# A change to a kernel

A Trainium2 kernel in Tile for eight cores. Each change is traced through the code before it is run; then its result is given, and at the end why.

## The inputs

From the reference program:

~~~python
kernel_name = 'mk_xattn_seq_d2_seqx_r2_5af85a'
~~~

The reference program's inputs, by name, type and shape, before any split over the cores:

~~~text
x: bfloat16 [16, 256, 512]
ctx_1024: bfloat16 [16, 256, 512]
L0_xattn_ln1_g: bfloat16 [512]
L0_xattn_ln1_b: bfloat16 [512]
L0_xattn_ln2_g: bfloat16 [512]
L0_xattn_ln2_b: bfloat16 [512]
L0_xattn_ln3_g: bfloat16 [512]
L0_xattn_ln3_b: bfloat16 [512]
L0_xattn_a1_wq: bfloat16 [512, 512]
L0_xattn_a1_wk: bfloat16 [512, 512]
L0_xattn_a1_wv: bfloat16 [512, 512]
L0_xattn_a1_wo: bfloat16 [512, 512]
L0_xattn_a1_bo: bfloat16 [512]
L0_xattn_a2_wq: bfloat16 [512, 512]
L0_xattn_a2_wk: bfloat16 [512, 512]
L0_xattn_a2_wv: bfloat16 [512, 512]
L0_xattn_a2_wo: bfloat16 [512, 512]
L0_xattn_a2_bo: bfloat16 [512]
L0_xattn_ff_w1: bfloat16 [512, 4096]
L0_xattn_ff_b1: bfloat16 [4096]
L0_xattn_ff_w2: bfloat16 [2048, 512]
L0_xattn_ff_b2: bfloat16 [512]
L0_xattn_d_q1: bfloat16 [1]
L0_xattn_d_k1: bfloat16 [1]
L0_xattn_d_v1: bfloat16 [1]
L0_xattn_d_w1: bfloat16 [1]
L0_xattn_d_q2: bfloat16 [1]
L0_xattn_d_k2: bfloat16 [1]
L0_xattn_d_v2: bfloat16 [1]
L0_xattn_d_w2: bfloat16 [1]
L1_xattn_ln1_w: bfloat16 [512]
L1_xattn_ln1_b: bfloat16 [512]
L1_xattn_ln2_w: bfloat16 [512]
L1_xattn_ln2_b: bfloat16 [512]
L1_xattn_Wq: bfloat16 [512, 512]
L1_xattn_bq: bfloat16 [512]
L1_xattn_Wk: bfloat16 [512, 512]
L1_xattn_bk: bfloat16 [512]
L1_xattn_Wv: bfloat16 [512, 512]
L1_xattn_bv: bfloat16 [512]
~~~

## The kernel

This version passes the check below.

~~~python
import concourse.tile as tile
from concourse import mybir
from concourse.masks import make_identity
from concourse.kernels.custom_comms.mesh import tile_mesh_allgather_device
F32 = mybir.dt.float32
BF = mybir.dt.bfloat16
F16 = mybir.dt.float16
I8 = mybir.dt.int8
I32 = mybir.dt.int32
A = mybir.AluOpType
AF = mybir.ActivationFunctionType
AX = mybir.AxisListType
D = 512
N = 256
NB = 2
SCALE0 = 32 ** -0.5
MAGIC = 1024.0
def input_shard_spec():
    s = ("core_a", "core_b", "hbm")
    return {"x": (s, None, None), "ctx_1024": (s, None, None)}
def kernel(tc, ins, outs):
    nc = tc.nc
    I = {k.replace("L0_xattn_", "a_").replace("L1_xattn_", "l_"): v for k, v in ins.items()}
    out = outs[0]
    with (
        tc.sbuf_pool(name="const", bufs=1) as cp,
        tc.sbuf_pool(name="work", bufs=2) as wp,
        tc.sbuf_pool(name="soft", bufs=3) as sp,
        tc.psum_pool(name="psS", bufs=2) as psS,
        tc.psum_pool(name="psM", bufs=2) as psM,
        tc.psum_pool(name="psA", bufs=1) as psA,
        tc.psum_pool(name="psT", bufs=1) as psT,
    ):
        wpair = [cp.tile([128, 8, D], BF, name=f"wpair{i}") for i in range(4)]
        def load_w(name, slot):
            t = wpair[slot // 2][:, 4 * (slot % 2):4 * (slot % 2) + 4, :]
            nc.sync.dma_start(out=t, in_=I[name][:, :].rearrange("(k p) n -> p k n", p=128))
            return t
        def kpn(ap):
            return ap.rearrange("(k p) n -> p k n", p=128)
        def load_T(ap, slot):
            t = wpair[slot // 2][:, 4 * (slot % 2):4 * (slot % 2) + 4, :]
            nc.sync.dma_start_transpose(t, ap)
            return t
        x0 = [cp.tile([128, 2, D], BF, name=f"x0_{b}") for b in range(NB)]
        def load_x(b):
            nc.sync.dma_start(out=x0[b][:], in_=I["x"][b, :, :].rearrange("(t p) d -> p t d", p=128))
        early = ["a_ln1_g", "a_ln1_b"]
        rows = ["a_ln2_g", "a_ln2_b", "a_ln3_g", "a_ln3_b",
                "l_ln1_w", "l_ln1_b", "l_ln2_w", "l_ln2_b", "l_bq", "l_bk"]
        dn = ["a_d_q1", "a_d_k1", "a_d_v1", "a_d_w1", "a_d_q2", "a_d_k2", "a_d_v2", "a_d_w2"]
        prow0 = cp.tile([8, 128], BF, name="prow0")
        prow = cp.tile([72, 128], BF, name="prow")
        drow = cp.tile([1, 8], BF, name="drow")
        small = []
        for i, nme in enumerate(early):
            small.append((prow0[4 * i:4 * i + 4, :], I[nme][:].rearrange("(c p) -> c p", p=128)))
        for i, nme in enumerate(dn):
            small.append((drow[0:1, i:i + 1], I[nme][None, :]))
        bc = {}
        for nme in ("a_ff_b2", "l_bv"):
            bc[nme] = cp.tile([128, D], BF, name="bc_" + nme)
        for nme in ("a_a1_bo", "a_a2_bo"):
            bc[nme] = cp.tile([1, D], BF, name="br_" + nme)
            small.append((bc[nme][:], I[nme][None, :]))
        for i, nme in enumerate(rows):
            small.append((prow[4 * i:4 * i + 4, :], I[nme][:].rearrange("(c p) -> c p", p=128)))
        small.append((prow[40:72, :], I["a_ff_b1"][:].rearrange("(c p) -> c p", p=128)))
        for nme in ("a_ff_b2", "l_bv"):
            small.append((bc[nme][:], I[nme][None, :].to_broadcast([128, D])))
        small.reverse()
        def load_small(n):
            for _ in range(n):
                dst, src = small.pop()
                nc.sync.dma_start(out=dst, in_=src)
        ident = cp.tile([128, 128], BF, name="ident")
        make_identity(nc, ident[:])
        load_x(0)
        load_small(10)
        warm = psM.tile([128, 4, 128], F32, name="mm")
        for i in range(48):
            nc.tensor.matmul(warm[:, i % 4, :], ident[:], ident[:], start=True, stop=True)
        wq1 = load_w("a_a1_wq", 0)
        load_x(1)
        wk1 = load_w("a_a1_wk", 1)
        load_small(1)
        wv1 = load_w("a_a1_wv", 2)
        load_small(4)
        ctxT = load_T(I["ctx_1024"][:, :, :].rearrange("b n d -> (b n) d"), 7)
        load_small(2)
        wk2 = load_w("a_a2_wk", 4)
        load_small(2)
        wv2 = load_w("a_a2_wv", 5)
        load_small(2)
        wo1 = load_w("a_a1_wo", 3)
        load_small(2)
        wq2 = load_w("a_a2_wq", 6)
        load_small(len(small))
        def load_ctx(ctx0, b):
            nc.sync.dma_start(out=ctx0[b][:], in_=I["ctx_1024"][b, :, :].rearrange("(t p) d -> p t d", p=128))
        def load_w1(w1, c, k):
            nc.sync.dma_start(out=w1[k][:, c], in_=I["a_ff_w1"][128 * k:128 * k + 128, c])
        def load_w2(w2, i):
            nc.sync.dma_start(out=w2[i][:], in_=kpn(I["a_ff_w2"][512 * i:512 * i + 512, :]))
        def late_loads(wo2, w1, w2, wkL, wvL, ctx0):
            late = [lambda: load_ctx(ctx0, 0),
                    lambda: nc.sync.dma_start_transpose(wkL[:], I["l_Wk"][:, :]),
                    lambda: nc.sync.dma_start_transpose(wvL[:], I["l_Wv"][:, :]),
                    lambda: load_ctx(ctx0, 1),
                    lambda: nc.sync.dma_start(out=wo2[:], in_=kpn(I["a_a2_wo"][:, :]))]
            for half in range(2):
                for i in (1, 0):
                    c = slice(2048 * i + 1024 * half, 2048 * i + 1024 * half + 1024)
                    for kk in (0, 2):
                        late.append(lambda c=c, kk=kk: (load_w1(w1, c, kk), load_w1(w1, c, kk + 1)))
            for i in range(4):
                late.append(lambda i=i: load_w2(w2, i))
            return late
        ones1 = cp.tile([1, 128], BF, name="ones1")
        nc.vector.memset(ones1[:], 1.0)
        m1024 = cp.tile([128, 1], BF, name="m1024")
        nc.vector.memset(m1024[:], -MAGIC)
        mhalf = cp.tile([128, 2], F32, name="mhalf")
        nc.vector.memset(mhalf[:], -0.5)
        epsc = cp.tile([128, 2], F32, name="epsc")
        nc.vector.memset(epsc[:], 1e-5)
        pc0_ps = psT.tile([128, 8], BF, name="tp")
        nc.tensor.transpose(pc0_ps[:], prow0[:], ident[0:8, 0:8])
        pc0 = cp.tile([128, 8], F32, name="pc0")
        nc.vector.tensor_copy(pc0[:], pc0_ps[:])
        pc = cp.tile([128, 72], F32, name="pc")
        col = {nme: pc0[:, 4 * i:4 * i + 4] for i, nme in enumerate(early)}
        col.update({nme: pc[:, 4 * i:4 * i + 4] for i, nme in enumerate(rows)})
        b1 = pc[:, 40:72]
        def late_params():
            pc_ps = psT.tile([128, 72], BF, name="tp")
            nc.tensor.transpose(pc_ps[:], prow[:], ident[0:72, 0:72])
            nc.vector.tensor_copy(pc[:], pc_ps[:])
        dps = psM.tile([128, 8], F32, name="mm")
        nc.tensor.matmul(dps[:], ones1[:], drow[:], start=True, stop=True)
        dd = cp.tile([128, 8], F32, name="dd")
        nc.vector.tensor_copy(dd[:], dps[:])
        dinv = cp.tile([128, 8], F32, name="dinv")
        nc.vector.reciprocal(dinv[:], dd[:])
        sc = cp.tile([128, 2], F32, name="sc")
        nsc = cp.tile([128, 2], F32, name="nsc")
        dwv = cp.tile([128, 2], F32, name="dwv")
        for i in range(2):
            o = 4 * i
            nc.vector.tensor_scalar(sc[:, i:i + 1], dd[:, o:o + 1], dd[:, o + 1:o + 2], SCALE0, A.mult, A.mult)
            nc.vector.tensor_scalar(nsc[:, i:i + 1], sc[:, i:i + 1], -1.0, None, A.mult)
            nc.vector.tensor_scalar(dwv[:, i:i + 1], dd[:, o + 2:o + 3], dd[:, o + 3:o + 4], None, A.mult)
        fl = cp.tile([128, 8], F32, name="fl")
        for i in range(2):
            nc.vector.tensor_scalar(fl[:, 2 * i:2 * i + 1], sc[:, i:i + 1], nsc[:, i:i + 1], 32.0 * 128 * 128, A.max, A.mult)
            nc.vector.tensor_scalar(fl[:, 2 * i:2 * i + 1], fl[:, 2 * i:2 * i + 1], 60.0, None, A.is_le)
            nc.vector.tensor_scalar(fl[:, 2 * i + 1:2 * i + 2], dd[:, 4 * i + 3:4 * i + 4], 254.5, 1.0, A.mult, A.is_ge)
        nc.vector.tensor_tensor(fl[:, 4:6], fl[:, 0:2], fl[:, 2:4], A.mult)
        fi = cp.tile([128, 1], I32, name="fi")
        nc.vector.tensor_tensor(fi[:], fl[:, 4:5], fl[:, 5:6], A.mult)
        def sreg(name, ap):
            r = nc.scalar.alloc_register(name)
            nc.scalar.reg_load(r, ap.bitcast(I32))
            return r
        rsc = [sreg(f"rsc{i}", sc[0:1, i:i + 1]) for i in range(2)]
        def ln_T(xt, g, bb, name, hT=None, acts=()):
            st = wp.tile([128, 2, 6], F32, name="st")
            mv = wp.tile([128, 2, 2], F32, name="mv")
            rs = wp.tile([128, 2], F32, name="rs")
            for t in range(2):
                nc.vector.bn_stats(st[:, t, :], xt[:, t, :])
            for t in range(2):
                nc.vector.bn_aggr(mv[:, t, :], st[:, t, :])
            nc.gpsimd.tensor_tensor(rs[:], mv[:, :, 1], epsc[:], A.add)
            nc.gpsimd.tensor_tensor(rs[:], rs[:], mhalf[:], A.pow)
            hn = wp.tile([128, 2, D], BF, name="hn")
            for t in range(2):
                nc.vector.tensor_scalar(hn[:, t, :], xt[:, t, :], mv[:, t, 0:1], rs[:, t:t + 1], A.subtract, A.mult)
            ps = psT.tile([128, 4, N], BF, name="tp")
            if hT is None:
                hT = wp.tile([128, 4, N], BF, name=name, tag="hT", bufs=2)
            for c in range(4):
                for t in range(2):
                    nc.tensor.transpose(ps[:, c, t * 128:(t + 1) * 128], hn[:, t, c * 128:(c + 1) * 128], ident[:])
            for c in range(4):
                if c in acts:
                    nc.scalar.activation(hT[:, c, :], ps[:, c, :], AF.Identity, scale=g[:, c:c + 1], bias=bb[:, c:c + 1])
                else:
                    nc.vector.tensor_scalar(hT[:, c, :], ps[:, c, :], g[:, c:c + 1], bb[:, c:c + 1], A.mult, A.add)
            return hT
        def proj_T(hT, w, evac):
            for m2 in range(2):
                ps = psM.tile([128, 2, N], F32, name="mm")
                for mm in range(2):
                    m = 2 * m2 + mm
                    for k in range(4):
                        nc.tensor.matmul(ps[:, mm, :], w[:, k, m * 128:(m + 1) * 128], hT[:, k, :],
                                         start=(k == 0), stop=(k == 3))
                evac(m2, ps)
        def proj_N(hT, w, evac, ks=(0, 1, 2, 3), brow=None):
            for t in range(2):
                ps = psM.tile([128, D], F32, name="mm")
                for k in ks:
                    nc.tensor.matmul(ps[:], hT[:, k, t * 128:(t + 1) * 128], w[:, k, :],
                                     start=(k == ks[0]), stop=(k == ks[3] and brow is None))
                if brow is not None:
                    nc.tensor.matmul(ps[:], ones1[:], brow[:], start=False, stop=True)
                evac(t, ps)
        def quant_to(dst, dcol, eng, copy=nc.gpsimd):
            def f(i, ps):
                q8 = wp.tile([128, 512], I8, name="q8", bufs=4)
                src = ps[:] if len(ps.shape) == 2 else ps[:].rearrange("p a b -> p (a b)")
                if eng[i % len(eng)] == "v":
                    first_q[0] = nc.vector.tensor_scalar(q8[:], src, dinv[:, dcol:dcol + 1], None, A.mult)
                else:
                    nc.scalar.activation(q8[:], src, AF.Copy, scale=dinv[:, dcol:dcol + 1])
                copy.tensor_copy(dst(i), q8[:])
            return f
        last_copy = [None]
        first_q = [None]
        last_act = [None]
        def q_proj(hT, w, dcol, name, eng, copy=nc.gpsimd):
            qT = wp.tile([128, 4, N], BF, name=name, tag=name[0] + "T", bufs=3 if name[0] == "q" else 4)
            proj_T(hT, w, quant_to(lambda i: qT[:, 2 * i:2 * i + 2, :].rearrange("p a b -> p (a b)"), dcol, eng, copy))
            return qT
        def v_proj(hT, w, dcol, name, eng):
            v = wp.tile([128, 2, D], BF, name=name, tag="v", bufs=4)
            proj_N(hT, w, quant_to(lambda i: v[:, i, :], dcol, eng))
            cps = psA.tile([128, 4], F32, name="ao")
            for g in range(4):
                for kt in range(2):
                    nc.tensor.matmul(cps[:, g:g + 1], v[:, kt, g * 128:(g + 1) * 128], m1024[:],
                                     start=(kt == 0), stop=(kt == 1))
            cb = wp.tile([128, 4], F32, name=name + "cb")
            nc.vector.tensor_copy(cb[:], cps[:])
            return v, cb
        def attn0(aoT, qT, kT, v, cb, li, fast, late, hooks, warm_s=True):
            avs = []
            def av(g, PT):
                ao = psA.tile([128, N], F32, name="ao")
                for kt in range(2):
                    for h in range(4):
                        nc.tensor.matmul(ao[32 * h:32 * h + 32, :], v[:, kt, g * 128 + 32 * h:g * 128 + 32 * h + 32],
                                         PT[:, 2 * h + kt, :], start=(kt == 0), stop=(kt == 1),
                                         tile_position=(0, 32 * h))
                nc.vector.tensor_scalar(aoT[:, g, :], ao[:], cb[:, g:g + 1], dwv[:, li:li + 1], A.add, A.mult)
            for g in range(4):
                e = sp.tile([128, 2, 4, N], BF if fast else F16, name="e", bufs=3)
                sums = sp.tile([128, 2, 4], F32, name="sums")
                r = sp.tile([128, 2, 4], F32, name="r")
                for pr in range(2):
                    S = psS.tile([128, 2, 2, N], F32, name="S")
                    for _ in range(2 if warm_s else 0):
                        nc.tensor.matmul(S[:, 0, :, :], ident[:], wo1[:, 0, :], start=True, stop=True)
                    for qt in range(2):
                        for j in range(2):
                            ro = 32 * (2 * pr + j)
                            s_mm = nc.tensor.matmul(S[:, j, qt, :], qT[ro:ro + 32, g, qt * 128:(qt + 1) * 128],
                                             kT[ro:ro + 32, g, :], start=True, stop=True)
                    if not fast:
                        mx = sp.tile([128, 2, 2], F32, name="mx")
                        nm = sp.tile([128, 2, 2], F32, name="nm")
                        nc.vector.tensor_reduce(mx[:], S[:], AX.X, A.max)
                        nc.vector.tensor_scalar(nm[:], mx[:], nsc[:, li:li + 1], None, A.mult)
                    for j in range(2):
                        for qt in range(2):
                            h = 2 * pr + j
                            if fast:
                                last_act[0] = nc.scalar.activation(e[:, qt, h, :], S[:, j, qt, :], AF.Exp, scale=rsc[li],
                                                                   accum_out=sums[:, qt, h:h + 1])
                            else:
                                last_act[0] = nc.scalar.activation(e[:, qt, h, :], S[:, j, qt, :], AF.Exp, bias=nm[:, j, qt:qt + 1],
                                                     scale=sc[:, li:li + 1], accum_out=sums[:, qt, h:h + 1])
                nc.vector.tensor_scalar(r[:], sums[:], dd[:, 4 * li + 3:4 * li + 4], None, A.mult)
                nc.vector.reciprocal(r[:], r[:])
                P = sp.tile([128, 2, 4, N], F16, name="P", bufs=3)
                PT = sp.tile([128, 8, N], F16, name="PT", bufs=3)
                for qt in range(2):
                    for h in range(4):
                        eng = nc.gpsimd if h == 3 else nc.vector
                        eng.tensor_scalar(P[:, qt, h, :], e[:, qt, h, :], r[:, qt, h:h + 1], MAGIC, A.mult, A.add)
                    flat = P[:, qt, :, :].rearrange("p a b -> p (a b)")
                    if not fast:
                        nc.vector.tensor_scalar(flat, flat, MAGIC + 255.0, MAGIC, A.min, A.max)
                    tr = nc.sync.dma_start_transpose(PT[:, :, qt * 128:(qt + 1) * 128], flat)
                    if qt == 1:
                        with tc.issue_after(tr.ins):
                            for ld in late[g]:
                                ld()
                avs.append(lambda g=g, PT=PT: av(g, PT))
                with tc.issue_after(s_mm.ins):
                    for f in hooks[g] + avs[:len(avs) - 2]:
                        f()
                avs = avs[-2:]
            return avs
        def bias_res(xt, bname, xb):
            for t in range(2):
                nc.gpsimd.tensor_tensor(xb[:, t, :], xt[:, t, :], bc[bname][:], A.add)
            return xb
        def o_proj(aoT, wo, brow, x, x1):
            proj_N(aoT, wo, lambda t, ps: nc.vector.tensor_tensor(x1[:, t, :], ps[:], x[:, t, :], A.add), (3, 2, 1, 0), brow)
        def ffn_up(hT, name, w1, hooks, n, c0=0):
            per = 2048 // n
            tiles = [sp.tile([128, per, n], BF, name=f"{name}{i}", tag="eP"[name == "actb"], bufs=3) for i in range(16 // per)]
            act = [tiles[hc // per][:, hc % per, :] for hc in range(16)]
            m = 256 // n
            for hp in range(16 // m):
                ps = psM.tile([128, 2, m, n], F32, name="mm")
                for s in (1, 0):
                    for i in range(m):
                        for k in range(4):
                            o = s * 2048 + (hp * m + i) * 128
                            mm = nc.tensor.matmul(ps[:, s, i, :], w1[k][:, o:o + 128], hT[:, k, c0:c0 + n],
                                                  start=(k == 0), stop=(k == 3))
                gl = wp.tile([128, m, n], BF, name="gl", tag="q8", bufs=4)
                for i in range(m):
                    hc = hp * m + i
                    with tc.issue_after(last_act[0].ins):
                        ga = nc.scalar.activation(gl[:, i, :], ps[:, 1, i, :], AF.Gelu, bias=b1[:, 16 + hc:17 + hc])
                    nc.vector.scalar_tensor_tensor(act[hc], ps[:, 0, i, :], b1[:, hc:hc + 1], gl[:, i, :], A.add, A.mult)
                if hp in hooks:
                    with tc.issue_after(mm.ins):
                        hooks[hp]()
            last_act[0] = ga
            return act
        def ffn_down(act, x3, w2, ts=(0, 1), c0=0):
            for t in ts:
                ps = psM.tile([128, D], F32, name="mm")
                for hc in range(16):
                    nc.tensor.matmul(ps[:], act[hc][:, t * 128 - c0:(t + 1) * 128 - c0], w2[hc // 4][:, hc % 4, :],
                                     start=(hc == 0), stop=(hc == 15))
                nc.vector.tensor_tensor(x3[:, t, :], ps[:], x3[:, t, :], A.add)
        def k_L(hT, kT, wkL):
            def ev(i, ps):
                for mm in range(2):
                    m = 2 * i + mm
                    nc.scalar.activation(kT[:, m, :], ps[:, mm, :], AF.Identity, bias=col["l_bk"][:, m:m + 1])
            proj_T(hT, wkL, ev)
        def q_L(x, t, wqL, early=False):
            st = wp.tile([128, 6], F32, name="stL")
            mv = wp.tile([128, 2], F32, name="mvL")
            rs = wp.tile([128, 1], F32, name="rsL")
            nc.vector.bn_stats(st[:], x[:, t, :])
            nc.vector.bn_aggr(mv[:], st[:])
            nc.gpsimd.tensor_tensor(rs[:], mv[:, 1:2], epsc[:, 0:1], A.add)
            nc.gpsimd.tensor_tensor(rs[:], rs[:], mhalf[:, 0:1], A.pow)
            hn = wp.tile([128, D], BF, name="hnL", tag="hn")
            nc.vector.tensor_scalar(hn[:], x[:, t, :], mv[:, 0:1], rs[:], A.subtract, A.mult)
            ps = psT.tile([128, 4, 128], BF, name="tp") if early else psM.tile([128, 4, 128], BF, name="mm")
            for c in range(4):
                nc.tensor.transpose(ps[:, c, :], hn[:, c * 128:(c + 1) * 128], ident[:])
            hT = wp.tile([128, 4, 128], BF, name="hLT", tag="hT", bufs=2)
            g, bb = col["l_ln1_w"], col["l_ln1_b"]
            for c in range(4):
                nc.vector.tensor_scalar(hT[:, c, :], ps[:, c, :], g[:, c:c + 1], bb[:, c:c + 1], A.mult, A.add)
            nc.gpsimd.tensor_tensor(x[:, t, :], x[:, t, :], bc["l_bv"][:], A.add)
            qT = wp.tile([128, 4, 128], BF, name="qLT", tag="kT", bufs=4)
            pq = psA.tile([128, 4, 128], F32, name="ao") if early else psM.tile([128, 4, 128], F32, name="mm")
            for m in range(4):
                for k in range(4):
                    nc.tensor.matmul(pq[:, m, :], wqL[:, k, m * 128:(m + 1) * 128], hT[:, k, :],
                                     start=(k == 0), stop=(k == 3))
            for m in range(4):
                nc.scalar.activation(qT[:, m, :], pq[:, m, :], AF.Identity, bias=col["l_bq"][:, m:m + 1])
            return qT
        def v_L(hT, v, wvL):
            proj_N(hT, wvL, lambda t, ps: nc.scalar.activation(v[:, t, :], ps[:], AF.Copy))
            return v
        def attnL(qT, kT, v, x, t, mine, done, last=False):
            for cc in range(2):
                S = psS.tile([128, 2, 2, N], F32, name="S")
                for ci in range(2):
                    for j in range(2):
                        ro = 64 * j
                        nc.tensor.matmul(S[:, j, ci, :], qT[ro:ro + 64, 2 * cc + ci, :],
                                         kT[ro:ro + 64, 2 * cc + ci, :], start=True, stop=True)
                mx = sp.tile([128, 2, 2], F32, name="mx")
                nm = sp.tile([128, 2, 2], F32, name="nm")
                sums = sp.tile([128, 2, 2], F32, name="sumsL")
                r = sp.tile([128, 2, 2], F32, name="rL")
                nc.vector.tensor_reduce(mx[:], S[:], AX.X, A.max)
                nc.vector.tensor_scalar(nm[:], mx[:], -0.125, None, A.mult)
                e = sp.tile([128, 2, 2, N], BF, name="eL", tag="PT", bufs=3)
                for ci in range(2):
                    for j in range(2):
                        with tc.issue_after(last_act[0].ins):
                            last_exp = nc.scalar.activation(e[:, ci, j, :], S[:, j, ci, :], AF.Exp, bias=nm[:, j, ci:ci + 1],
                                                 scale=0.125, accum_out=sums[:, ci, j:j + 1])
                last_act[0] = last_exp
                tp = psT.tile([128, 4, 2, 128], BF, name="tp")
                for ci in range(2):
                    for j in range(2):
                        for kt in range(2):
                            nc.tensor.transpose(tp[:, 2 * ci + j, kt, :], e[:, ci, j, kt * 128:(kt + 1) * 128], ident[:])
                eT = sp.tile([128, 4, 2, 128], BF, name="eT", tag="e", bufs=3)
                for ci in range(2):
                    src = tp[:, 2 * ci:2 * ci + 2, :, :].rearrange("p a b c -> p (a b c)")
                    dst = eT[:, 2 * ci:2 * ci + 2, :, :].rearrange("p a b c -> p (a b c)")
                    if ci and last:
                        nc.vector.tensor_copy(dst, src)
                    else:
                        nc.scalar.activation(dst, src, AF.Copy)
                o = psA.tile([128, 4, 64], F32, name="ao")
                for hh in range(4):
                    for kt in range(2):
                        h = 4 * cc + hh
                        nc.tensor.matmul(o[:, hh, :], eT[:, hh, kt, :], v[:, kt, h * 64:(h + 1) * 64],
                                         start=(kt == 0), stop=(kt == 1))
                nc.vector.reciprocal(r[:], sums[:])
                for hh in range(4):
                    hs = slice(256 * cc + 64 * hh, 256 * cc + 64 * hh + 64)
                    nc.vector.scalar_tensor_tensor(mine[:, hs], o[:, hh, :], r[:, hh // 2, hh % 2:hh % 2 + 1],
                                                   x[:, t, hs], A.mult, A.add)
                done(cc)
        def pre1(hT, eng):
            qT = q_proj(hT, wq1, 0, "q1T", "v")
            kT = q_proj(hT, wk1, 1, "k1T", eng)
            v, cb = v_proj(hT, wv1, 2, "v1", eng)
            return qT, kT, v, cb
        def ln1(b):
            return ln_T(x0[b], col["a_ln1_g"], col["a_ln1_b"], "h1T", h3[b])
        def kv2(b):
            hT = ctxT[:, :, b * N:(b + 1) * N]
            kT = q_proj(hT, wk2, 5, "k2T", "va")
            v, cb = v_proj(hT, wv2, 6, "v2", "va")
            k2[b] = (kT, v, cb)
        def kvL(b, wkL, wvL, ctx0):
            hT = ln_T(ctx0[b], col["l_ln2_w"], col["l_ln2_b"], "hcT")
            k_L(hT, kl[b][0], wkL)
            v_L(hT, kl[b][1], wvL)
        a1 = [None] * 2
        p1 = [None] * 2
        k2 = [None] * 2
        kl = [(cp.tile([128, 4, N], BF, name=f"kLT{b}"), cp.tile([128, 2, D], BF, name=f"vL{b}")) for b in range(NB)]
        q2 = [None] * 2
        x1 = [None] * 2
        a2 = [None] * 2
        x2 = [cp.tile([128, 2, D], F32, name=f"x2_{b}") for b in range(NB)]
        def post1(b):
            x1[b] = wp.tile([128, 2, D], F32, name="x1")
            o_proj(a1[b], wo1, bc["a_a1_bo"], x0[b], x1[b])
            hT = ln_T(x1[b], col["a_ln2_g"], col["a_ln2_b"], "h2T", acts=(1, 3))
            q2[b] = q_proj(hT, wq2, 4, "q2T", "va", copy=nc.vector)
        def post2(b, wo2):
            o_proj(a2[b], wo2, bc["a_a2_bo"], x1[b], x2[b])
            ln_T(x2[b], col["a_ln3_g"], col["a_ln3_b"], "h3T", h3[b], acts=(1, 3))
        h3 = [cp.tile([128, 4, N], BF, name=f"h3T{b}") for b in range(NB)]
        h1 = ln1(0)
        flag = nc.values_load(fi[0:1, 0:1], min_val=0, max_val=1)
        def gather(b, t, mine, every, cols):
            tile_mesh_allgather_device(tc, every, mine, "R p f -> S p R f", replica_groups=[list(range(8))])
            nc.sync.dma_start(
                out=out[:, :, :].rearrange("(r b) (t p) d -> p r (b t) d", r=8, t=2)[:, :, 2 * b + t, cols],
                in_=every)
        def lastL(b, t, qT):
            mine = wp.tile([128, D], BF, name=f"mine{b}{t}", tag="x1")
            i = 2 * b + t
            if i < 3:
                every = cp.tile([128, 8, D], BF, name=f"every{i}", tag=f"big{i}")[:]
                attnL(qT, *kl[b], x2[b], t, mine,
                      lambda cc: gather(b, t, mine[:], every, slice(0, D)) if cc else None)
            else:
                every = [cp.tile([128, 8, 256], BF, name=f"every{i}{cc}", tag=("big3", "wkL")[cc])[:] for cc in range(2)]
                attnL(qT, *kl[b], x2[b], t, mine,
                      lambda cc: gather(b, t, mine[:, 256 * cc:256 * cc + 256], every[cc], slice(256 * cc, 256 * cc + 256)), True)
        def arm(fast):
            wo2 = cp.tile([128, 4, D], BF, name="wo2")
            w1 = [cp.tile([128, 4096], BF, name=f"w1_{i}", tag=f"big{i}") for i in range(4)]
            w2 = [cp.tile([128, 4, D], BF, name=f"w2_{i}") for i in range(4)]
            wkL = cp.tile([128, 4, D], BF, name="wkL")
            wvL = cp.tile([128, 4, D], BF, name="wvL")
            ctx0 = [cp.tile([128, 2, D], BF, name=f"ctx_{b}") for b in range(NB)]
            rest = late_loads(wo2, w1, w2, wkL, wvL, ctx0)
            none = [[], [], [], []]
            def new_ao(a, b):
                a[b] = wp.tile([128, 4, N], BF, name="aoT")
                return a[b]
            p1[0] = pre1(h1, "a")
            q_done = first_q[0]
            av = attn0(new_ao(a1, 0), *p1[0], 0, fast, none, none, warm_s=False)
            with tc.issue_after(q_done.ins):
                h11 = ln1(1)
            p1[1] = pre1(h11, "v")
            late_params()
            av = attn0(new_ao(a1, 1), *p1[1], 0, fast, [[], rest[0:1], rest[1:2], rest[2:3]], [[av[0], lambda: kv2(0)], [av[1], lambda: post1(0)], [], []])
            av = attn0(new_ao(a2, 0), q2[0], *k2[0], 1, fast, [rest[4:5], rest[5:6], rest[6:7], rest[7:8]], [[av[0], lambda: kv2(1)], [av[1], lambda: post1(1)], [], []])
            av = attn0(new_ao(a2, 1), q2[1], *k2[1], 1, fast, [rest[8:9], rest[3:4], [], rest[9:]], [[av[0], lambda: kvL(0, wkL, wvL, ctx0)], [av[1], lambda: post2(0, wo2)], [], []])
            act = ffn_up(h3[0], "acta", w1, {1: av[0], 3: av[1], 5: lambda: post2(1, wo2)}, N)
            kvL(1, wkL, wvL, ctx0)
            wqL = cp.tile([128, 4, D], BF, name="wqL", tag="wo2")
            nc.sync.dma_start_transpose(wqL[:], I["l_Wq"][:, :])
            bias_res(x2[0], "a_ff_b2", x2[0])
            ffn_down(act, x2[0], w2)
            bias_res(x2[1], "a_ff_b2", x2[1])
            qL = [None] * 4
            def q_(b, t, early=True):
                qL[2 * b + t] = q_L(x2[b], t, wqL, early)
            act = ffn_up(h3[1], "actb", w1, {8: lambda: q_(0, 0), 11: lambda: q_(0, 1)}, N)
            lastL(0, 0, qL[0])
            lastL(0, 1, qL[1])
            ffn_down(act, x2[1], w2)
            for t in range(2):
                q_(1, t, False)
            for t in range(2):
                lastL(1, t, qL[2 + t])
        with tc.If(flag == 1) as cmp:
            arm(True)
        with cmp.Else():
            arm(False)
~~~

## The check

Each version is built for the chip and then run in the instruction-level simulator with its race detector on. The run must end, and the outputs must be finite and agree with the reference within bounds. A version can fail by a data race, a semaphore race, a deadlock, NaN or inf, wrong values, a read of memory that it has not written, or a refusal by the build. The simulator fills memory that was never written with NaN and refuses most reads of bytes that still belong to an earlier tile. Tile gives a tile its slot at its first write; tiles of one tag take their slots in the order in which the code first writes them, while other ready work may be reordered; a deadlock over slots is found when the kernel is built. The race detector takes semaphore waits and drains, with what follows from them, as order. Queue order serves between TensorE's matmuls and transposes, except in the row-tile case below; on another engine it does not order a compute instruction's write after an earlier compute instruction's read, whatever the distance. It also counts as data races, when nothing orders them, two engines on one PSUM bank and 32-partition quadrant, reads included; two matmuls from different row tiles of one tiling mode into one bank and quadrant; and two Pool instructions in which different Q7 cores both read or both write the same 16 partitions, the cores being counted from each operand's start partition. A wait on an engine's compute instruction covers its earlier compute instructions. Most reads of SBUF or PSUM bytes last written under another tensor's name are refused, padding included.

## Change 1, to the kernel above

~~~diff
--- before.py
+++ after.py
@@ -220,10 +220,10 @@
         first_q = [None]
         last_act = [None]
         def q_proj(hT, w, dcol, name, eng, copy=nc.gpsimd):
-            qT = wp.tile([128, 4, N], BF, name=name, tag=name[0] + "T", bufs=3 if name[0] == "q" else 4)
+            qT = wp.tile([128, 4, N], BF, name=name, tag=name[0] + "T", bufs=2 if name[0] == "q" else 4)
             proj_T(hT, w, quant_to(lambda i: qT[:, 2 * i:2 * i + 2, :].rearrange("p a b -> p (a b)"), dcol, eng, copy))
             return qT
-        def v_proj(hT, w, dcol, name, eng):
+        def v_proj(hT, w, dcol, name, eng, li):
             v = wp.tile([128, 2, D], BF, name=name, tag="v", bufs=4)
             proj_N(hT, w, quant_to(lambda i: v[:, i, :], dcol, eng))
             cps = psA.tile([128, 4], F32, name="ao")
@@ -232,73 +232,104 @@
                     nc.tensor.matmul(cps[:, g:g + 1], v[:, kt, g * 128:(g + 1) * 128], m1024[:],
                                      start=(kt == 0), stop=(kt == 1))
             cb = wp.tile([128, 4], F32, name=name + "cb")
-            nc.vector.tensor_copy(cb[:], cps[:])
+            nc.vector.tensor_scalar(cb[:], cps[:], dwv[:, li:li + 1], None, A.mult)
             return v, cb
-        def attn0(aoT, qT, kT, v, cb, li, fast, late, hooks, warm_s=True):
-            avs = []
-            def av(g, PT):
-                ao = psA.tile([128, N], F32, name="ao")
-                for kt in range(2):
-                    for h in range(4):
-                        nc.tensor.matmul(ao[32 * h:32 * h + 32, :], v[:, kt, g * 128 + 32 * h:g * 128 + 32 * h + 32],
-                                         PT[:, 2 * h + kt, :], start=(kt == 0), stop=(kt == 1),
-                                         tile_position=(0, 32 * h))
-                nc.vector.tensor_scalar(aoT[:, g, :], ao[:], cb[:, g:g + 1], dwv[:, li:li + 1], A.add, A.mult)
-            for g in range(4):
-                e = sp.tile([128, 2, 4, N], BF if fast else F16, name="e", bufs=3)
-                sums = sp.tile([128, 2, 4], F32, name="sums")
-                r = sp.tile([128, 2, 4], F32, name="r")
-                for pr in range(2):
-                    S = psS.tile([128, 2, 2, N], F32, name="S")
-                    for _ in range(2 if warm_s else 0):
-                        nc.tensor.matmul(S[:, 0, :, :], ident[:], wo1[:, 0, :], start=True, stop=True)
-                    for qt in range(2):
-                        for j in range(2):
-                            ro = 32 * (2 * pr + j)
-                            s_mm = nc.tensor.matmul(S[:, j, qt, :], qT[ro:ro + 32, g, qt * 128:(qt + 1) * 128],
-                                             kT[ro:ro + 32, g, :], start=True, stop=True)
-                    if not fast:
-                        mx = sp.tile([128, 2, 2], F32, name="mx")
-                        nm = sp.tile([128, 2, 2], F32, name="nm")
-                        nc.vector.tensor_reduce(mx[:], S[:], AX.X, A.max)
-                        nc.vector.tensor_scalar(nm[:], mx[:], nsc[:, li:li + 1], None, A.mult)
+        def attn0(i, qT, kT, aoT, vcb, li, fast, late, hooks, warm):
+            gp = i % 2
+            e = sp.tile([128, 2, 4, N], BF if fast else F16, name="e", bufs=3)
+            sums = sp.tile([128, 2, 4], F32, name="sums")
+            r = sp.tile([128, 2, 4], F32, name="r")
+            for pr in range(2):
+                S = psS.tile([128, 2, 2, N], F32, name="S")
+                for _ in range(warm):
+                    nc.tensor.matmul(S[:, 0, :, :], ident[:], wo1[:, 0, :], start=True, stop=True)
+                for gi in range(2):
                     for j in range(2):
-                        for qt in range(2):
-                            h = 2 * pr + j
-                            if fast:
-                                last_act[0] = nc.scalar.activation(e[:, qt, h, :], S[:, j, qt, :], AF.Exp, scale=rsc[li],
-                                                                   accum_out=sums[:, qt, h:h + 1])
-                            else:
-                                last_act[0] = nc.scalar.activation(e[:, qt, h, :], S[:, j, qt, :], AF.Exp, bias=nm[:, j, qt:qt + 1],
-                                                     scale=sc[:, li:li + 1], accum_out=sums[:, qt, h:h + 1])
-                nc.vector.tensor_scalar(r[:], sums[:], dd[:, 4 * li + 3:4 * li + 4], None, A.mult)
-                nc.vector.reciprocal(r[:], r[:])
-                P = sp.tile([128, 2, 4, N], F16, name="P", bufs=3)
-                PT = sp.tile([128, 8, N], F16, name="PT", bufs=3)
-                for qt in range(2):
-                    for h in range(4):
-                        eng = nc.gpsimd if h == 3 else nc.vector
-                        eng.tensor_scalar(P[:, qt, h, :], e[:, qt, h, :], r[:, qt, h:h + 1], MAGIC, A.mult, A.add)
-                    flat = P[:, qt, :, :].rearrange("p a b -> p (a b)")
-                    if not fast:
-                        nc.vector.tensor_scalar(flat, flat, MAGIC + 255.0, MAGIC, A.min, A.max)
-                    tr = nc.sync.dma_start_transpose(PT[:, :, qt * 128:(qt + 1) * 128], flat)
-                    if qt == 1:
-                        with tc.issue_after(tr.ins):
-                            for ld in late[g]:
-                                ld()
-                avs.append(lambda g=g, PT=PT: av(g, PT))
-                with tc.issue_after(s_mm.ins):
-                    for f in hooks[g] + avs[:len(avs) - 2]:
-                        f()
-                avs = avs[-2:]
-            return avs
+                        ro = 32 * (2 * pr + j)
+                        s_mm = nc.tensor.matmul(S[:, j, gi, :], qT[ro:ro + 32, 2 * gp + gi, :],
+                                                kT[ro:ro + 32, 2 * gp + gi, :], start=True, stop=True)
+                if not fast:
+                    mx = sp.tile([128, 2, 2], F32, name="mx")
+                    nm = sp.tile([128, 2, 2], F32, name="nm")
+                    nc.vector.tensor_reduce(mx[:], S[:], AX.X, A.max)
+                    nc.vector.tensor_scalar(nm[:], mx[:], nsc[:, li:li + 1], None, A.mult)
+                for j in range(2):
+                    for gi in range(2):
+                        h = 2 * pr + j
+                        if fast:
+                            last_act[0] = nc.scalar.activation(e[:, gi, h, :], S[:, j, gi, :], AF.Exp, scale=rsc[li],
+                                                               accum_out=sums[:, gi, h:h + 1])
+                        else:
+                            last_act[0] = nc.scalar.activation(e[:, gi, h, :], S[:, j, gi, :], AF.Exp, bias=nm[:, j, gi:gi + 1],
+                                                               scale=sc[:, li:li + 1], accum_out=sums[:, gi, h:h + 1])
+            nc.vector.tensor_scalar(r[:], sums[:], dd[:, 4 * li + 3:4 * li + 4], None, A.mult)
+            nc.vector.reciprocal(r[:], r[:])
+            P = sp.tile([128, 2, 4, N], F16, name="P", bufs=3)
+            PT = sp.tile([128, 2, 8, 128], F16, name="PT", bufs=3)
+            for gi in range(2):
+                for h in range(4):
+                    eng = nc.gpsimd if h == 3 else nc.vector
+                    eng.tensor_scalar(P[:, gi, h, :], e[:, gi, h, :], r[:, gi, h:h + 1], MAGIC, A.mult, A.add)
+                flat = P[:, gi, :, :].rearrange("p a b -> p (a b)")
+                if not fast:
+                    nc.vector.tensor_scalar(flat, flat, MAGIC + 255.0, MAGIC, A.min, A.max)
+                tr = nc.sync.dma_start_transpose(PT[:, gi, :, :], flat)
+            with tc.issue_after(tr.ins):
+                for ld in late:
+                    ld()
+            def av():
+                v, cb = vcb()
+                ao = psA.tile([128, 2, 128], F32, name="ao")
+                for gi in range(2):
+                    g = 2 * gp + gi
+                    for kt in range(2):
+                        for h in range(4):
+                            nc.tensor.matmul(ao[32 * h:32 * h + 32, gi, :], v[:, kt, g * 128 + 32 * h:g * 128 + 32 * h + 32],
+                                             PT[:, gi, 2 * h + kt, :], start=(kt == 0), stop=(kt == 1),
+                                             tile_position=(0, 32 * h))
+                nc.vector.scalar_tensor_tensor(aoT[:, 2 * gp:2 * gp + 2, :], ao[:], dwv[:, li:li + 1],
+                                               cb[:, 2 * gp:2 * gp + 2].unsqueeze(2).to_broadcast([128, 2, 128]), A.mult, A.add)
+            avs[i] = av
+            with tc.issue_after(s_mm.ins):
+                for f in hooks:
+                    f()
+        avs = [None] * 16
+        def o_tile(aoT, wo, brow, x, x1, t):
+            ps = psM.tile([128, D], F32, name="mm")
+            for k in (3, 2, 1, 0):
+                nc.tensor.matmul(ps[:], aoT[:, k, :], wo[:, k, :], start=(k == 3), stop=False)
+            nc.tensor.matmul(ps[:], ones1[:], brow[:], start=False, stop=True)
+            nc.vector.tensor_tensor(x1[:, t, :], ps[:], x[:, t, :], A.add)
+            st = wp.tile([128, 6], F32, name="stL")
+            mv = wp.tile([128, 2], F32, name="mvL")
+            rs = wp.tile([128, 1], F32, name="rsL")
+            nc.vector.bn_stats(st[:], x1[:, t, :])
+            nc.vector.bn_aggr(mv[:], st[:])
+            nc.gpsimd.tensor_tensor(rs[:], mv[:, 1:2], epsc[:, 0:1], A.add)
+            nc.gpsimd.tensor_tensor(rs[:], rs[:], mhalf[:, 0:1], A.pow)
+            hn = wp.tile([128, D], BF, name="hnt", tag="hn")
+            nc.vector.tensor_scalar(hn[:], x1[:, t, :], mv[:, 0:1], rs[:], A.subtract, A.mult)
+            return hn
+        def t_tile(hn, hT, g, bb):
+            ps = psT.tile([128, 4, 128], BF, name="tp")
+            for c in range(4):
+                nc.tensor.transpose(ps[:, c, :], hn[:, c * 128:(c + 1) * 128], ident[:])
+            for c in range(4):
+                if c % 2:
+                    nc.scalar.activation(hT[:, c, :], ps[:, c, :], AF.Identity, scale=g[:, c:c + 1], bias=bb[:, c:c + 1])
+                else:
+                    nc.vector.tensor_scalar(hT[:, c, :], ps[:, c, :], g[:, c:c + 1], bb[:, c:c + 1], A.mult, A.add)
+        def q2_tile(hT, qT):
+            ps = psM.tile([128, 4, 128], F32, name="mm")
+            for m in range(4):
+                for k in range(4):
+                    nc.tensor.matmul(ps[:, m, :], wq2[:, k, m * 128:(m + 1) * 128], hT[:, k, :],
+                                     start=(k == 0), stop=(k == 3))
+            quant_to(lambda i: qT[:].rearrange("p a b -> p (a b)"), 4, "v", copy=nc.vector)(0, ps)
         def bias_res(xt, bname, xb):
             for t in range(2):
                 nc.gpsimd.tensor_tensor(xb[:, t, :], xt[:, t, :], bc[bname][:], A.add)
             return xb
-        def o_proj(aoT, wo, brow, x, x1):
-            proj_N(aoT, wo, lambda t, ps: nc.vector.tensor_tensor(x1[:, t, :], ps[:], x[:, t, :], A.add), (3, 2, 1, 0), brow)
         def ffn_up(hT, name, w1, hooks, n, c0=0):
             per = 2048 // n
             tiles = [sp.tile([128, per, n], BF, name=f"{name}{i}", tag="eP"[name == "actb"], bufs=3) for i in range(16 // per)]
@@ -412,38 +443,14 @@
                     nc.vector.scalar_tensor_tensor(mine[:, hs], o[:, hh, :], r[:, hh // 2, hh % 2:hh % 2 + 1],
                                                    x[:, t, hs], A.mult, A.add)
                 done(cc)
-        def pre1(hT, eng):
-            qT = q_proj(hT, wq1, 0, "q1T", "v")
-            kT = q_proj(hT, wk1, 1, "k1T", eng)
-            v, cb = v_proj(hT, wv1, 2, "v1", eng)
-            return qT, kT, v, cb
         def ln1(b):
             return ln_T(x0[b], col["a_ln1_g"], col["a_ln1_b"], "h1T", h3[b])
-        def kv2(b):
-            hT = ctxT[:, :, b * N:(b + 1) * N]
-            kT = q_proj(hT, wk2, 5, "k2T", "va")
-            v, cb = v_proj(hT, wv2, 6, "v2", "va")
-            k2[b] = (kT, v, cb)
         def kvL(b, wkL, wvL, ctx0):
             hT = ln_T(ctx0[b], col["l_ln2_w"], col["l_ln2_b"], "hcT")
             k_L(hT, kl[b][0], wkL)
             v_L(hT, kl[b][1], wvL)
-        a1 = [None] * 2
-        p1 = [None] * 2
-        k2 = [None] * 2
         kl = [(cp.tile([128, 4, N], BF, name=f"kLT{b}"), cp.tile([128, 2, D], BF, name=f"vL{b}")) for b in range(NB)]
-        q2 = [None] * 2
-        x1 = [None] * 2
-        a2 = [None] * 2
         x2 = [cp.tile([128, 2, D], F32, name=f"x2_{b}") for b in range(NB)]
-        def post1(b):
-            x1[b] = wp.tile([128, 2, D], F32, name="x1")
-            o_proj(a1[b], wo1, bc["a_a1_bo"], x0[b], x1[b])
-            hT = ln_T(x1[b], col["a_ln2_g"], col["a_ln2_b"], "h2T", acts=(1, 3))
-            q2[b] = q_proj(hT, wq2, 4, "q2T", "va", copy=nc.vector)
-        def post2(b, wo2):
-            o_proj(a2[b], wo2, bc["a_a2_bo"], x1[b], x2[b])
-            ln_T(x2[b], col["a_ln3_g"], col["a_ln3_b"], "h3T", h3[b], acts=(1, 3))
         h3 = [cp.tile([128, 4, N], BF, name=f"h3T{b}") for b in range(NB)]
         h1 = ln1(0)
         flag = nc.values_load(fi[0:1, 0:1], min_val=0, max_val=1)
@@ -471,21 +478,79 @@
             wvL = cp.tile([128, 4, D], BF, name="wvL")
             ctx0 = [cp.tile([128, 2, D], BF, name=f"ctx_{b}") for b in range(NB)]
             rest = late_loads(wo2, w1, w2, wkL, wvL, ctx0)
-            none = [[], [], [], []]
-            def new_ao(a, b):
-                a[b] = wp.tile([128, 4, N], BF, name="aoT")
-                return a[b]
-            p1[0] = pre1(h1, "a")
+            h1T = [h1, None]
+            q, kv, qs, aoT, hn, x1 = {}, {}, {}, {}, {}, {}
+            def ln_1():
+                with tc.issue_after(q_done.ins):
+                    h1T[1] = ln1(1)
+            def q1(b, eng="v"):
+                q[b] = q_proj(h1T[b], wq1, 0, "q1T", eng)
+            def k1(b, eng="v"):
+                kv[0, b, 0] = q_proj(h1T[b], wk1, 1, "k1T", eng)
+            def v1(b, eng="v"):
+                kv[0, b, 1] = v_proj(h1T[b], wv1, 2, "v1", eng, 0)
+            def k2(b):
+                kv[1, b, 0] = q_proj(ctxT[:, :, b * N:(b + 1) * N], wk2, 5, "k2T", "va")
+            def v2(b):
+                kv[1, b, 1] = v_proj(ctxT[:, :, b * N:(b + 1) * N], wv2, 6, "v2", "va", 1)
+            def o1(u):
+                b, t = divmod(u, 2)
+                if t == 0:
+                    x1[b] = wp.tile([128, 2, D], F32, name="x1")
+                hn[u] = o_tile(aoT[u], wo1, bc["a_a1_bo"], x0[b], x1[b], t)
+            def t1(u):
+                hn[u, 1] = wp.tile([128, 4, 128], BF, name="h2T")
+                t_tile(hn[u], hn[u, 1], col["a_ln2_g"], col["a_ln2_b"])
+            def q2(u):
+                qs[u] = wp.tile([128, 4, 128], BF, name="q2u")
+                q2_tile(hn[u, 1], qs[u])
+            def o2(u):
+                b, t = divmod(u, 2)
+                hn[u] = o_tile(aoT[4 + u], wo2, bc["a_a2_bo"], x1[b], x2[b], t)
+            def t2(u):
+                b, t = divmod(u, 2)
+                t_tile(hn[u], h3[b][:, :, 128 * t:128 * t + 128], col["a_ln3_g"], col["a_ln3_b"])
+            def av(i):
+                avs[i]()
+            hcT = [None]
+            def lnc():
+                hcT[0] = ln_T(ctx0[0], col["l_ln2_w"], col["l_ln2_b"], "hcT")
+            hooks = {
+                0: [(ln_1,), (v1, 0)],
+                1: [(q1, 1)],
+                2: [(k1, 1), (late_params,)],
+                3: [(av, 0), (v1, 1)],
+                4: [(av, 1), (o1, 0)],
+                5: [(av, 2), (k2, 0), (t1, 0)],
+                6: [(av, 3), (q2, 0), (o1, 1)],
+                7: [(av, 4), (v2, 0), (t1, 1)],
+                8: [(av, 5), (q2, 1), (o1, 2)],
+                9: [(av, 6), (k2, 1), (t1, 2)],
+                10: [(av, 7), (q2, 2), (o1, 3)],
+                11: [(av, 8), (v2, 1), (t1, 3)],
+                12: [(av, 9), (q2, 3), (o2, 0)],
+                13: [(av, 10), (lnc,), (t2, 0)],
+                14: [(av, 11), (lambda: k_L(hcT[0], kl[0][0], wkL),), (o2, 1)],
+                15: [(av, 12), (t2, 1), (lambda: v_L(hcT[0], kl[0][1], wvL),)],
+            }
+            late = {1: rest[4:5], 2: rest[0:1], 3: rest[1:2], 4: rest[2:3], 5: rest[5:6], 6: rest[6:7], 7: rest[7:8],
+                    8: rest[8:9], 9: rest[9:10], 10: rest[10:11], 11: rest[11:12], 12: rest[12:13], 13: rest[3:4], 15: rest[13:]}
+            q1(0)
             q_done = first_q[0]
-            av = attn0(new_ao(a1, 0), *p1[0], 0, fast, none, none, warm_s=False)
-            with tc.issue_after(q_done.ins):
-                h11 = ln1(1)
-            p1[1] = pre1(h11, "v")
-            late_params()
-            av = attn0(new_ao(a1, 1), *p1[1], 0, fast, [[], rest[0:1], rest[1:2], rest[2:3]], [[av[0], lambda: kv2(0)], [av[1], lambda: post1(0)], [], []])
-            av = attn0(new_ao(a2, 0), q2[0], *k2[0], 1, fast, [rest[4:5], rest[5:6], rest[6:7], rest[7:8]], [[av[0], lambda: kv2(1)], [av[1], lambda: post1(1)], [], []])
-            av = attn0(new_ao(a2, 1), q2[1], *k2[1], 1, fast, [rest[8:9], rest[3:4], [], rest[9:]], [[av[0], lambda: kvL(0, wkL, wvL, ctx0)], [av[1], lambda: post2(0, wo2)], [], []])
-            act = ffn_up(h3[0], "acta", w1, {1: av[0], 3: av[1], 5: lambda: post2(1, wo2)}, N)
+            k1(0, "a")
+            for i in range(16):
+                u = i // 2
+                li, b, t = u // 4, u // 2 % 2, u % 2
+                if i % 2 == 0:
+                    aoT[u] = wp.tile([128, 4, 128], BF, name="aoT", bufs=4)
+                qT = qs[u - 4] if li else q[b][:, :, 128 * t:128 * t + 128]
+                attn0(i, qT, kv[li, b, 0], aoT[u], lambda li=li, b=b: kv[li, b, 1], li, fast, late.get(i, []),
+                      [lambda f=f: f[0](*f[1:]) for f in hooks[i]], 0)
+            act = ffn_up(h3[0], "acta", w1, {
+                0: lambda: (av(13), o2(2)),
+                2: lambda: (av(14), t2(2)),
+                4: lambda: (av(15), o2(3)),
+                7: lambda: t2(3)}, N)
             kvL(1, wkL, wvL, ctx0)
             wqL = cp.tile([128, 4, D], BF, name="wqL", tag="wo2")
             nc.sync.dma_start_transpose(wqL[:], I["l_Wq"][:, :])
~~~

### Trace

1. The hunks in order.
   - `q_proj`: tag `qT` goes from 3 slots to 2. `v_proj` gains `li`, and `cb` becomes `cps*dwv`.
   - `attn0`: one call now covers one 128-query tile and two head groups. PT becomes `[128, 2, 8, 128]`, ao `[128, 2, 128]`, and av moves into `avs[i]`.
   - New `o_tile`, `t_tile` and `q2_tile` use tags `hn`, `stL`, `mvL`, `rsL`, `tp`, `mm` and `q8`. `o_proj`, `pre1`, `kv2`, `post1` and `post2` go.
   - `arm`: new dictionaries of hooks and late loads; new tags `h2T` and `q2u` (default 2 slots); `aoT` becomes `[128, 4, 128]` with `bufs=4`; warm is 0.

2. Algebra of `cb`. Old: `(ao + cb)*dwv`. New: `ao*dwv + cps*dwv`, the same value. The offset 1024·Σv may be near 1e6 in integer units, so fp32 rounding costs around 0.1 unit against a result of hundreds that is rounded to BF anyway. Values hold.

3. Operands of the new `scalar_tensor_tensor`: in0 is `ao[:]` in PSUM, in1 is `cb[...]` in SBUF with a stride-0 last dim, and the output is SBUF. That is one PSUM tensor input, which VectorE allows. All three shapes are `[128,2,128]`.

4. Indices. For i=0, gp=0 and g is 0 and 1; S reads `qT[ro:ro+32, 2*gp+gi, :]`, M=128, against 256 keys. The flat P row has 1024 elements, chunk `2h+kt`, transposed into `PT[:, gi, :, :]`; av reads `PT[:, gi, 2 * h + kt, :]`. They agree. For i=15, u=7 and t=1, so `qs[3]` and `aoT[7]` are used, and gp=1 gives g=2,3.

5. PSUM. S puts j in separate banks, so row tiles 32(2pr+j) of one tile do not share a bank. ao fits one bank (1 KiB); the gi=0 groups end at kt=1 before gi=1 sets start, and the four h lie in different quadrants, so clearing bits hurts no open group. `t_tile` alternates ScalarE and VectorE on one `tp` bank; Tile serializes same-bank accesses of two engines within one tile. Bank totals: psS 4, psM 2, psA 1, psT 1, which is 8.

6. Are dictionary values set before use? q[1] at hook 1 and kv[0,1,0] at hook 2, before attn0(4). kv[1,0,0] at hook 5 and qs[0] at hook 6, before attn0(8). qs[1] at hook 8 before attn0(10); kv[1,1,0] at hook 9 and qs[2] at hook 10 before attn0(12); qs[3] at hook 12 before attn0(14). `vcb()` runs late: av(4) at hook 7 after v1(1) at hook 3, av(8) at hook 11 after v2(0) at hook 7, av(12) at hook 15 after v2(1) at hook 11. o1(0) at hook 4 follows av(0) and av(1); o2(3) follows av(15) in ffn_up hook 4. Every reader has its writer.

7. Does PT with 3 slots deadlock? PT[3] is written in attn0(3), but PT[0] is freed by av(0), traced in hook 3 after it. av(0) needs the ao slot (freed once v1(0)'s cb is written), PT[0], v, and a PE edge behind `s_mm` of i=3. That S needs slots freed by the Exps of i=2, and those write e[2], which has the third of the three `e` slots and waits for no earlier e. None needs PT[3]. The blocked transposes hold only SP, and av(0) can be placed first. Middle trip i=9: PT[9] waits for av(6), first in hook 9; the earlier ao user, av(5), is free. Last, i=15 waits for av(12) in hook 15. No cycle appears.

8. Other slots. aoT[4] (av(8), hook 11) reuses aoT[0], done at o1(0). qs[2] at hook 10 reuses qs[0], last read in attn0(9). kT has four users, then qLT. hn at hook 12 (o2(0)) and hook 13 (lnc) are two live, and t2(0) frees one. x1 has two, then `mine`. `ln_1` nests `issue_after` inside `issue_after`; the edges point backwards, to earlier instructions.

9. Space. Changed: qT −2048 B; aoT 4×1024 against 2×2048, unchanged; h2T +2048; q2u +2048. Net +2048 B per partition. The total stands close to the limit, so it is added up.
   - const: wpair 32768, x0 4096, prow0/prow/drow 528, bc 4096, ident 256, ones1/m1024/mhalf/epsc 274, pc0 through fi 444, kl 8192, x2 8192, h3 4096, wo2 4096, w1 32768, w2 16384, wkL and wvL 8192, ctx 4096. Sum 128478.
   - work: st/mv/rs 144, hn 4096, hT 4096, q8 2048, qT 4096, kT 8192, v 8192, the two cb 64, aoT 4096, x1 8192, h2T 2048, q2u 2048, stL/mvL/rsL 72. Sum 47384.
   - soft: e, P and PT 12288 each, sums and r 192, mx and nm 96, sumsL and rL 96. Sum 37248.
   - Total 213110 B.

10. The Trainium skill's SBUF page gives 224 KiB active less 16 KiB of descriptor scratch on trn2, about 208 KiB, or 212992 B. 213110 exceeds that by 118 B. Tiles are padded to 32 bytes per partition, so m1024, rs, mvL, rsL, fi and the like add several hundred bytes more. The old total, 211062 B plus that padding, stays under 212992, consistent with the version that passes.

11. Can any of it be shared away? The three pools are open together in one `with`; each tag holds its bufs at the size of its largest tile. `wqL` already shares `wo2`, `every` shares `big` and `wkL`, `acta` shares `e`, `eL` shares `PT`, `mine` shares `x1`. `h2T` and `q2u` carry no shared tag: their default tag is their own name. Nothing closes the gap.

12. Weighing. The dataflow, banks and slot order trace clean; the longer PT distance and the nested `issue_after` are lesser risks. The space sum overruns on every schedule, and the pool layout is settled at build, ahead of any run. The doubt is that the usable limit is stated only approximately and the excess is small. The forecast is that the build refuses the kernel for lack of SBUF.

Verdict before the run: the build refuses it (chance of passing: 36 in 100).

### Result

The version was refused by the build.

~~~text
ValueError: Not enough space for pool "soft" with 36.5625 kb per partition, max_allocated=0 in MemoryType.SB. There was 35.625 kb per partition left
Pool allocated at kernel.py:34
~~~

## Trying a fix

Steps 9 and 10 found this overrun, charging 2048 B each to `h2T` and `q2u`. The message puts pool "soft" at 36.5625 kb against 35.625 kb left, so 0.9375 kb, or 960 B, is missing. Step 11 missed that `h2T` can join tag `hT`, idle until hook 13.

~~~diff
--- before.py
+++ after.py
@@ -500,5 +500,5 @@
                 hn[u] = o_tile(aoT[u], wo1, bc["a_a1_bo"], x0[b], x1[b], t)
             def t1(u):
-                hn[u, 1] = wp.tile([128, 4, 128], BF, name="h2T")
+                hn[u, 1] = wp.tile([128, 4, 128], BF, name="h2T", tag="hT", bufs=2)
                 t_tile(hn[u], hn[u, 1], col["a_ln2_g"], col["a_ln2_b"])
             def q2(u):
~~~

Dropping the own `h2T` slots frees 2048 B against 960 B missing, leaving 1088 B. In tag `hT` the four `h2T` tiles are written at hooks 5, 7, 9 and 11 and read by `q2` one hook later, so `lnc` at hook 13 and `kvL(1)` find released slots. What remains is a fault that the space refusal hid, such as the longer PT lag, where `av(0)` is traced after the writes of the fourth PT, or the broadcast operand `cb`. Chance of passing: 73 in 100.

The patched version passed the check.

The run confirms that the printed sizes now fit and that no build-time deadlock or race follows; the patched version was not run on a chip. For the check it cures the fault, since the space is really saved. It gives up separate slots: the first `hcT` write now waits for the third `h2T` tile's last read. By the code `q2u` could join tag `qT` instead, which no run tested.

## Why change 1 failed

One tag shares its slots at the size of its largest tile, and a tile without a `tag` takes its own name as its tag and so adds slots of its own, unless that name is already a tag of the pool. This comes from how the pools work. A pool that did not grow can be the one refused, because it only gets what the pools reserved before it leave over.

Before the change, `ln_T` made the `h2T` tile with `tag="hT", bufs=2`, in slots that `hcT` and `hLT` also use. The new `t1` kept the name and lost the tag.

On a chip. The build refuses this version, so no program exists and nothing reaches a chip.

The trace in hindsight. The forecast was right, for the real cause; steps 9 and 10 decided it.

Step 9's "Sum 37248" is the sum before padding: `mx`, `nm`, `sumsL` and `rL` pad from 16 to 32 B, so "soft" is 37440 B, the 36.5625 kb of the message.

Step 10's "exceeds that by 118 B" leaves padding out, as that step itself says. Padding adds 194 B in const, 296 B in work and 192 B in soft, 682 B in all, which makes 800 B over. The message shows 960 B; the last 160 B are not explained by the printed lines.

The net of +2048 B in step 9 holds. Step 11's "Nothing closes the gap" is false: giving `h2T` the tag `hT` closes it. The result settles step 12's doubt whether the approximate limit binds. The patched version passed, so neither the PT distance nor the nested `issue_after` of step 12 hid a second fault that the check finds.

To carry over. When a change to a kernel whose SBUF is nearly full adds tiles without a `tag` or under a new one, count each new tag or name as bufs times the size of its largest tile padded to 32 bytes, and, where the SBUF pools are open together, set the net growth against the slack of the SBUF pool opened last.
